# A change to a kernel

A Trainium2 kernel in raw Bass. Each change is traced through the code before it is run; then its result is given, and at the end why.

## The inputs

From the reference program:

~~~python
kernel_name = 'mk_gps_d1_gnn_r32_48c606'
~~~

The reference program's inputs, by name, type and shape:

~~~text
x: float32 [3125, 256]
src: int32 [50000]
dst: int32 [50000]
L0_gnn_W: float32 [256, 256]
L0_gnn_b: float32 [256]
L0_gnn_a_src: float32 [1, 8, 32]
L0_gnn_a_trg: float32 [1, 8, 32]
L0_mix_w_qkv: float32 [768, 256, 5]
L0_mix_bn_gamma: float32 [768]
L0_mix_bn_beta: float32 [768]
L0_mix_w_dw: float32 [768, 1, 5]
L0_mix_w_pw: float32 [768, 32, 1]
L0_mix_w_res: float32 [256, 512, 1]
L0_mix_b_res: float32 [256]
L0_ffn_Wr: float32 [256, 8]
L0_ffn_br: float32 [8]
L0_ffn_W1: float32 [8, 256, 256]
L0_ffn_b1: float32 [8, 256]
L0_ffn_g1: float32 [8, 256]
L0_ffn_be1: float32 [8, 256]
L0_ffn_m1: float32 [8, 256]
L0_ffn_v1: float32 [8, 256]
L0_ffn_W2: float32 [8, 256, 256]
L0_ffn_b2: float32 [8, 256]
L0_ffn_g2: float32 [8, 256]
L0_ffn_be2: float32 [8, 256]
L0_ffn_m2: float32 [8, 256]
L0_ffn_v2: float32 [8, 256]
L0_ffn_Wo: float32 [8, 256, 256]
L0_ffn_bo: float32 [8, 256]
~~~

## The kernel

This version passes the check below. Parts that the changes do not touch are left out, as marked.

~~~python
# ... lines 1 to 3 stand in the diff
import concourse.bass as bass
from concourse import mybir
F32 = mybir.dt.float32
F32R = mybir.dt.float32r
BF16 = mybir.dt.bfloat16
I32 = mybir.dt.int32
I16 = mybir.dt.int16
ALU = mybir.AluOpType
ACT = mybir.ActivationFunctionType
AX = mybir.AxisListType
P = 128
N = 3125
E = 50000
F = 256
KC = F // P
H = 8
DH = F // H
NT = -(-N // P)
LASTN = N - (NT - 1) * P
# ... lines 23 to 30 left out
NX = 8
# ... lines 32 to 55 left out
LOG_AT = 7
TARGETS_IN = 11
EARLY_NORMS = 13
PARTS = 3
XS = 4
BLOCKS = 7
BLOCK_TILES = [NT // BLOCKS + (i < NT % BLOCKS) for i in range(BLOCKS)]
FIRST_TILE = [sum(BLOCK_TILES[:b]) for b in range(BLOCKS)]
STEPS = [(e, i) for i in range(BLOCKS) for e in range(2)] + [(e, i) for e in range(2, NX) for i in range(BLOCKS)]
RAMP = 2 * BLOCKS
SHARE = RAMP + 1
FIRST_STEP = {e: STEPS.index((e, 0)) for e in range(NX)}
LAST_STEP = {e: STEPS.index((e, BLOCKS - 1)) for e in range(NX)}
SPLIT = {FIRST_STEP[e] - 2 + m: (e, m) for e in range(2, NX) for m in range(3)}
# ... lines 70 to 76 stand in the diff
TURNS = -(-NT // STRIPS)
MAXB = 512
# ... lines 79 to 84 stand in the diff
    if count > 0:
        eng.wait_ge(sem, count)
class Chain:
    def __init__(self, eng, sem):
        self.eng, self.sem, self.n = eng, sem, 0
    def link(self, ins):
        ins.then_inc(self.sem, 1)
        self.n += 1
        self.eng.wait_ge(self.sem, self.n)
def program(nc, a, out):
    with ExitStack() as ctx:
        def sb(name, shape, dt=F32):
            return ctx.enter_context(nc.sbuf_tensor(name, shape, dt))
        def sem(name):
            return ctx.enter_context(nc.semaphore(name))
        table = nc.dram_tensor("projected_rows", [NPAD, ROW], F32, kind="Internal").ap()
        dst16 = nc.dram_tensor("targets16", [NG * EG], I16, kind="Internal").ap()
        bank = [ctx.enter_context(nc.psum_tensor(f"bank{i}", [P, 512], F32)) for i in range(8)]
        b_q, b_k, b_v, b_o, b_z, b_hte = bank[:6]
        b_seg = bank[6:8]
        with ExitStack() as late:
            def late_sb(name, columns_, dt=F32R):
                return late.enter_context(nc.sbuf_tensor(name, [P, columns_], dt))
# ... lines 108 to 110 left out
            g3_all = late_sb("gates3", NT * STRIP, F32)
            gT3 = late_sb("gatesT", TURNS * P)
            bo_split = late_sb("bo_split", F)[:, :]
            late_sb("under_sums", (NT + 1 - 8) * ROW - NT * STRIP - TURNS * P - F, F32)
            frh_all = late_sb("frh", KC * NPAD)
            frl_all = late_sb("frl", KC * NPAD)
            ew_all = late_sb("ew", 2 * 2 * 3 * KC * F)
# ... lines 118 to 123 left out
        ew = ew_all[:, :].rearrange("p (i h m k f) -> p i h m k f", i=2, h=2, m=3, k=KC)
# ... lines 125 to 127 left out
        hidh = [hil[0:2], second_h]
        hidl = [hil[2:4], second_l]
        g3 = g3_all[:, :].rearrange("p (t r) -> p t r", r=STRIP)
        with ExitStack() as early_stack:
            def early_sb(name, columns_, dt=F32):
                return early_stack.enter_context(nc.sbuf_tensor(name, [P, columns_], dt))
# ... lines 134 to 138 left out
        FM = sb("feat_rows", [P, KC, NPAD])
        mixed = FM[:, :, :].rearrange("p c (t n) -> p t c n", n=P)
        ACC = sb("sums", [P, NT + 1, ROW])
# ... lines 142 to 213 left out
        gate = sb("gate", [P, NT, NX])
# ... lines 215 to 233 left out
        S = ohf[1][:, 0:2 * XP].rearrange("p (k n) -> p k n", k=KC)
# ... lines 235 to 242 left out
        nd = {k: nodes[:, i, :] for i, k in enumerate(names)}
        s = {}
        for names_ in (
# ... lines 246 to 257 left out
            "frh_ready frl_ready lg_mm sm_in sm_out gates g3_hi g3_in gt_tr gt_ready bo_clear bo_in bo_mm x2b ff_ready scaled rows_added",
            "w_hi w_lo h1_mm h1_r h1_hi h1_lo h2_mm h2_r h2_hi h2_lo y_mm y_add y_tile out_done out_act",
# ... lines 260 to 264 left out
        dstf = [sem(f"dstf{i}") for i in range(2)]
        x_back = [sem(f"x_back{i}") for i in range(2)]
        w_raw = [sem(f"w_raw{i}") for i in range(2)]
        def exps(par, chunks=EC):
            return b_seg[par][:, EXPS:EXPS + chunks * H].rearrange("p (c h) -> p c h", c=chunks)
        def rounds_of(t):
            if t == -1:
                return (0,), (1, 2)
            first_ = 3 * (t // 2 + 1)
            both = ((first_,), (first_ + 1,)) if t % 2 == 0 else ((first_ + 2,), ())
            return tuple(tuple(r for r in slot if r < ROUNDS) for slot in both)
        def round_of(r):
            pair, part = divmod(r, 3)
            start = 2 * pair * P
# ... lines 279 to 288 stand in the diff
            return bank[n % 2] if n < NT else bank[6 + (n - NT) % 2]
        def project_bank(t):
            return bank[2 + t % AHEAD]
        block = ctx.enter_context(nc.Block())
        @block.sync
        def _(sp):
            sp.dma_start(wT, a["WT"].rearrange("(c p) i -> p c i", p=P)).then_inc(s["w_in"], 16)
            full = (NT - 1) * P
            for part, t in zip(x_part, range(0, NT - 1, XT)):
                sp.dma_start(x_in[:, t:t + XT, 0:F], a["x"][t * P:(t + XT) * P, :].rearrange("(t p) f -> p t f", p=P)).then_inc(part, 16)
            sp.wait_ge(s["x_pad"], 1)
            sp.dma_start(x_in[0:LASTN, NT - 1, 0:F], a["x"][full:N, :]).then_inc(s["x_last"], 16)
            sp.wait_ge(s["edge_fill"], 2)
            whole = (NG - 1) * EG
# ... lines 303 to 319 left out
            def targets(g):
                edges = CHUNKS[g] * P
                need(sp, s["dstb_free"], g - 1)
# ... lines 323 to 332 left out
            def weights(e):
                for m, w in enumerate(("W1", "W2", "Wo")):
                    src = a[w][e:e + 1].rearrange("e (k p) f -> p (e k) f", p=P)
                    sp.dma_start(raw[e % 2][:, m], src).then_inc(w_raw[e % 2], 16)
            def rows_back(b):
                first_ = FIRST_TILE[b]
                whole_ = min(BLOCK_TILES[b], NT - 1 - first_)
                src = a["x"][first_ * P:(first_ + whole_) * P, :].rearrange("(t p) f -> p t f", p=P)
                sp.dma_start(xst[b % 2][:, 0:whole_, :], src).then_inc(x_back[b % 2], 16)
                if whole_ < BLOCK_TILES[b]:
# ... lines 343 to 353 left out
                    weights(0)
                    weights(1)
            sp.wait_ge(s["bo_clear"], 1)
            for q in range(STRIPS):
                for part in range(3):
                    row = q * STRIP + part * NX
                    sp.dma_start(bo_raw[row:row + NX, :], a["bo"]).then_inc(s["bo_in"], 16)
            for b in range(2, BLOCKS):
                sp.wait_ge(s["rows_added"], b - 1)
                rows_back(b)
            for e in range(2, NX):
                sp.wait_ge(s["w_hi"], 3 * (e - 1))
                sp.wait_ge(s["w_lo"], 3 * (e - 1))
# ... lines 367 to 373 stand in the diff
            sp.wait_ge(s["y_tile"], 1)
            store(sp, t - 2, 0, P, "out_done")
            sp.wait_ge(s["y_tile"], 3)
            store(sp, t, 0, EVEN_ROWS, "out_done")
            sp.wait_ge(s["out_done"], 16 * (NT - 1))
            sp.wait_ge(s["out_act"], 32)
        @block.gpsimd
        def _(pool):
            g = nc.gpsimd
            chain = Chain(pool, s["gchain"])
            g.memset(x_in[:, NT - 1, 0:F], 0.0).then_inc(s["x_pad"], 1)
            g.memset(ablk[:, :, :], 0.0).then_inc(s["ablk_zero"], 1)
            g.memset(ones[:, :], 1.0).then_inc(s["consts"], 1)
# ... lines 387 to 396 left out
            def gather(grp):
                slot, t = grp % SLOTS, grp - LEAD - MIX0
                need(pool, s["g_free"], grp - SLOTS + 1)
                need(pool, s["seg_ready"], grp - LEAD)
                for c in range(CHUNKS[grp]):
                    if c == 5:
                        need(pool, s["hte_ready"], grp - LEAD + 2)
# ... lines 404 to 416 left out
        def _(act):
# ... lines 418 to 426 left out
            for c in range(KC):
                for q in range(per_chunk):
                    h = c * per_chunk + q
                    rows = slice(q * DH, (q + 1) * DH)
                    ins = A.copy(ablk[rows, c, h:h + H + 1:H], acol[rows, c:c + 3:2])
# ... lines 432 to 444 left out
            def inverse_root(y, v, count):
                act.wait_ge(s["rsq_in"], count)
# ... lines 447 to 475 left out
            A.copy(S[:, 0, 0:F + 1], bank[0][:, 0:F + 1]).then_inc(s["s_copied"], 1)
            act.wait_ge(s["sym_tr"], 1)
            A.copy(S[:, 1, 0:F + 1], bank[1][:, 0:F + 1]).then_inc(s["s_copied"], 1)
# ... lines 479 to 490 left out
            def squares(t):
                for m in range(3):
# ... lines 493 to 495 left out
                    need(act, s["u_evac"], 3 * t + m - 1)
                    A.activation(spill[(3 * t + m) % 2], bank[m][:, :], ACT.Square, accum_out=sq3[t % 2][:, m:m + 1]).then_inc(s["u_evac"], 1)
            def epsilon(t):
                e = epsr[t % 2]
                act.wait_ge(s["fsq_ready"], t + 1)
                need(act, s["no2_ready"], t - 1)
# ... lines 502 to 508 left out
            def batch_norm(r):
                pair, chunks, _, cols = round_of(r)
                act.wait_ge(s["z_mm"], r + 1)
                for i, c in enumerate(chunks):
                    ins = A.activation(TT[pair % 2][:, c, 0:cols], b_z[:, i * 256:i * 256 + cols], ACT.Relu,
                                       bias=baff[:, 1, c:c + 1], scale=baff[:, 0, c:c + 1])
                ins.then_inc(s["z_evac"], 1)
            def mixed_out(t):
                act.wait_ge(s["r_mm"], t + 1)
                A.copy(mixed[:, t], b_o[:, 0:F].rearrange("p (c n) -> p c n", c=KC)).then_inc(s["mixed_ready"], 1)
            def norms(t):
                act.wait_ge(s["ft_ready"], t + 1)
                need(act, s["nf2_ready"], t)
                A.activation(nspill[:, 0:F].rearrange("p (c n) -> p c n", c=KC), mixed[:, t], ACT.Square,
                             accum_out=nd["nf2"][:, t:t + 1]).then_inc(s["nf2_ready"], 1)
# ... lines 524 to 535 stand in the diff
                A.activation(nd["rs"][:, tiles], nd["t1"][:, tiles], ACT.Exp, scale=-0.5).then_inc(s["rsq_out"], 1)
            exponentials(0)
            exponentials(1)
            act.wait_ge(s["rsq_in"], 4)
            chain.link(A.activation(tiny[:, 12:18], tiny[:, 6:12], ACT.Ln))
            A.activation(tiny[:, 18:24], tiny[:, 12:18], ACT.Exp, scale=-0.5).then_inc(s["rsq_out"], 1)
            act.wait_ge(s["baff_ready"], 1)
            for g in range(NG):
                t = g - MIX0
                if 0 <= t - 1 < NT:
                    out_features(t - 1)
                if 0 <= t < NT:
                    squares(t)
                if 1 <= g < NG - 1:
# ... lines 550 to 559 left out
                if g == NA + MIX0 + 1:
                    act.wait_ge(s["rsq_in"], 5)
                    scale_in(slice(0, NA))
# ... lines 563 to 565 left out
                if g == NT + MIX0:
                    act.wait_ge(s["rsq_in"], 6)
                    scale_in(slice(NA, NT))
# ... lines 569 to 578 left out
                if g == NT + MIX0 + 2:
# ... lines 580 to 583 left out
                    for tt in range(FIRST_TILE[2]):
                        scaled(tt)
                if g == NT + MIX0 + 3:
                    for tt in range(FIRST_TILE[2], NT):
# ... lines 588 to 592 left out
            def rstd(i):
                first_, n = PIECES[i]
                act.wait_ge(s["rstd_in"], i + 1)
                cols = slice(first_, first_ + n)
                chain.link(A.activation(nd["t2"][:, cols], nd["t1"][:, cols], ACT.Ln))
                A.activation(nd["rstd"][:, cols], nd["t2"][:, cols], ACT.Exp, scale=-0.5).then_inc(s["rstd_out"], 1)
            def norm2(i):
                first_, n = PIECES[i]
                act.wait_ge(s["xs2_in"], i + 1)
                for t in range(first_, first_ + n):
                    A.activation(ACC[:, t, 0:F].rearrange("p (c n) -> p c n", c=KC), mixed[:, t], ACT.Identity,
                                 bias=nd["nb"][:, t:t + 1], scale=nd["rstd"][:, t:t + 1]).then_inc(s["xs2_ready"], 1)
            def features2(t, n, half):
                act.wait_ge(s["tr2_done"], t + n)
                A.copy(FRH[:, :, t * P:(t + n) * P].rearrange("p k (t n) -> p k t n", n=P),
                       bank[6 + half][:, 0:n * F].rearrange("p (t k n) -> p k t n", k=KC, n=P)).then_inc(s["frh_ready"], n)
            def softmax(b):
                act.wait_ge(s["sm_in"], b + 1)
                tiles = slice(FIRST_TILE[b], FIRST_TILE[b] + BLOCK_TILES[b])
                A.activation(gate[:, tiles, :], gate[:, tiles, :], ACT.Exp).then_inc(s["sm_out"], 1)
            def hidden(n, layer):
                (e, b), par = STEPS[n], n % 2
                cols = columns(b)
                mm, done, hi, lo = (s[f"h{layer + 1}_{x}"] for x in ("mm", "r", "hi", "lo"))
                for m in range(KC):
                    act.wait_ge(mm, n * KC + m + 1)
                    if m == 0:
                        need(act, lo, n)
                    j = e * KC + m
                    A.activation(hid[layer][:, m, 0:cols], bank[2 * layer + m][:, 0:cols], ACT.Relu, bias=faff[:, 2 * layer + 1, j:j + 1],
                                 scale=faff[:, 2 * layer, j:j + 1]).then_inc(done, 1)
# ... lines 624 to 630 stand in the diff
                for half, (t, n) in enumerate(HALVES[b]):
                    features2(t, n, half)
            rstd(0)
            norm2(0)
            rstd(1)
            features2(*HALVES[0][0], 0)
            norm2(1)
            features2(*HALVES[0][1], 1)
            hidden(0, 0)
            rstd(2)
            norm2(2)
            features_of(1)
            total = NX * BLOCKS
            for n in range(total):
# ... lines 645 to 650 left out
                if n + 1 < total:
# ... lines 652 to 661 left out
                if n == SHARE - 2:
                    act.wait_ge(s["gates"], BLOCKS)
                    A.copy(g3[:, :, 0:NX].bitcast(F32R), gate[:, :, :])
                    A.copy(g3[:, :, 2 * NX:3 * NX].bitcast(F32R), gate[:, :, :])
                    act.wait_ge(s["bo_in"], 16 * 3 * STRIPS)
                    A.copy(bo_hi.bitcast(F32R), bo_raw).then_inc(s["g3_hi"], 1)
                if n == SHARE:
                    act.wait_ge(s["gt_tr"], 1)
                    A.copy(gT3[:, 0:4 * P], bank[6][:, 0:4 * P])
                    A.copy(gT3[:, 4 * P:6 * P], bank[7][:, 0:2 * P])
                    A.copy(gT3[0:STRIP, 6 * P:7 * P], bank[7][0:STRIP, 2 * P:3 * P]).then_inc(s["gt_ready"], 1)
            act.wait_ge(s["y_tile"], 2)
            store(act, NT - 2, 0, P, "out_act")
            act.wait_ge(s["y_tile"], 3)
            store(act, NT - 1, EVEN_ROWS, LASTN, "out_act")
        @block.tensor
        def _(pe):
            T = nc.tensor
            pe.wait_ge(s["idn"], 1)
            pe.wait_ge(s["wt_ready"], 1)
            for k in range(KC):
                for c in range(KC):
                    ins = T.transpose(b_hte[:, k * F + c * P:k * F + (c + 1) * P], wT[:, c, k * P:(k + 1) * P], ident[:, :])
            ins.then_inc(s["wt_mm"], 1)
            pe.wait_ge(s["wa_ready"], 2)
            for k in range(KC):
                for c in range(KC):
                    T.matmul(b_z[:, k * 2 * H:(k + 1) * 2 * H], wT[:, c, k * P:(k + 1) * P], ablk[:, c, :], start=(c == 0), stop=(c == KC - 1))
            for c in range(KC):
                ins = T.matmul(b_z[:, 64:64 + 2 * H], bcolb[:, c, :], ablk[:, c, :], start=(c == 0), stop=(c == KC - 1))
            ins.then_inc(s["wa_mm"], 1)
            def turn(n):
# ... lines 694 to 700 left out
                need(pe, s["fs_ready"], n - 1)
                for c in range(KC):
                    ins = T.transpose(turn_bank(n)[:, c * P:(c + 1) * P], x_in[:, t, c * P:(c + 1) * P], ident[:, :])
                ins.then_inc(s["tr_done"], 1)
            def project(t):
                pe.wait_ge(s["fs_ready"], t + 1)
                need(pe, s["hst_done"], t - AHEAD + 1)
                for c in range(KC):
                    ins = T.matmul(project_bank(t)[:, 0:HW], FM[:, c, t * P:(t + 1) * P], wx[:, c, :], start=(c == 0), stop=(c == KC - 1))
# ... lines 710 to 720 left out
            T.matmul(b_o[:, 0:F], avg[:, :], x_in[:, 0, 0:F], start=True, stop=True)
            for k in range(KC):
                ins = T.matmul(b_o[:, F + k:F + k + 1], x_in[:, 0, k * P:(k + 1) * P], avg[:, 0:1], start=True, stop=True)
# ... lines 724 to 727 left out
            T.transpose(b_hte[0:2, 0:P], mx2[:, 0:2], ident[:, :]).then_inc(s["cm_tr"], 1)
            pe.wait_ge(s["rng_ready"], 1)
            T.matmul(b_v[:, 0:4 * NG], ones[0:NG, :], rng_d, start=True, stop=True).then_inc(s["rng_mm"], 1)
            pe.wait_ge(s["cm_red"], 1)
            T.matmul(b_hte[:, 256:257], ones[0:2, :], mxr[:, :], start=True, stop=True).then_inc(s["cm_mm"], 1)
            def covariance(tiles):
                for t in tiles:
                    pe.wait_ge(s["shifted"], t + 1)
                    rows = P if t < NT - 1 else LASTN
                    for m in range(KC):
                        cols_ = slice(m * P, F + 1)
                        ins = T.matmul(bank[m][:, cols_], x_in[0:rows, t, m * P:(m + 1) * P], x_in[0:rows, t, cols_],
                                       start=(t == 0), stop=(t == NT - 1))
                return ins
            def spread():
                pe.wait_ge(s["w_mix"], 80)
                pe.wait_ge(s["s_copied"], 1)
                T.transpose(bank[1][:, 0:P], S[:, 0, P:F], ident[:, :]).then_inc(s["sym_tr"], 1)
                pe.wait_ge(s["s_copied"], 2)
                for m in range(KC):
                    for o, w in ((bank[2 + m][:, 0:512], slice(0, 512)), (bank[m][:, 0:256], slice(512, C2))):
                        for k in range(KC):
                            ins = T.matmul(o, S[:, k, m * P:(m + 1) * P], wqkv[:, k, w], start=(k == 0), stop=(k == KC - 1))
                ins.then_inc(s["sw_mm"], 1)
            def variances():
                pe.wait_ge(s["prod_ready"], 1)
                for c in range(MC):
                    for m in range(KC):
                        T.matmul(b_o[:, c:c + 1], prod[:, m, c * P:(c + 1) * P], ones[:, 0:1], start=(m == 0), stop=(m == KC - 1))
                    for m in range(KC):
                        ins = T.matmul(b_o[:, 8 + 2 * c:10 + 2 * c], wqkv[:, m, c * P:(c + 1) * P], dk[:, m, :], start=(m == 0), stop=(m == KC - 1))
# ... lines 759 to 763 left out
            def per_edge(g):
                par, w = g % 2, PARTS * H
                for c in range(CHUNKS[g]):
                    ins = T.matmul(b_hte[:, c * w:(c + 1) * w], ohT[par][:, c * P:(c + 1) * P], hsel[par][:, :], start=True, stop=True)
                return ins
            def targets(g):
                pe.wait_ge(s["win_ready"], g + 1)
                need(pe, s["zl_ready"], g)
                per_edge(g).then_inc(s["hte_ready"], 1)
            def sums_of(g):
                ch = CHUNKS[g]
                for c in range(ch):
                    ins = T.matmul(b_seg[g % 2][:, 0:ROW], oh[g % 2][:, c, :], G[g % SLOTS][:, c, :], start=(c == 0), stop=(c == ch - 1))
                return ins
            later = {}
            def more_targets(g):
                more = later[g] = pe.value_load(tab[0:1, g:g + 1, 1], min_val=0, max_val=NPAD // P)
                with pe.If(more > 0):
                    with pe.Fori(0, more) as w:
                        done = pe.snap(turns_a)
                        pe.wait_ge(s["xoT"], done + 1)
                        per_edge(g).then_inc(s["xhte"], 1)
                        pe.reg_add(turns_a, turns_a, 1)
            def more_sums(g):
                more = later.pop(g)
                with pe.If(more > 0):
                    with pe.Fori(0, more) as w:
                        done = pe.snap(turns_b)
                        pe.wait_ge(s["xoh"], done + 1)
                        sums_of(g).then_inc(s["xseg"], 1)
                        pe.reg_add(turns_b, turns_b, 1)
            def sums(g):
                pe.wait_ge(s["msg_ready"], g + 1)
                need(pe, s["acc_done"], g - 1)
                sums_of(g).then_inc(s["seg_ready"], 1)
            def channels(r):
# ... lines 800 to 802 left out
                need(pe, s["z_evac"], r)
                for i, c in enumerate(chunks):
                    for k in range(KC):
                        ins = T.matmul(b_z[:, i * 256:i * 256 + cols], wqkv[:, k, c * P:(c + 1) * P], FM[:, k, start:start + cols],
                                       start=(k == 0), stop=(k == KC - 1))
                ins.then_inc(s["z_mm"], 1)
            def u_rows(t):
                pe.wait_ge(s["z_evac"], 3 * (t // 2 + 1))
                need(pe, s["o_ready"], t)
                need(pe, s["u_evac"], 3 * t)
                for m in range(3):
                    for h in range(2):
                        c = 2 * m + h
                        ins = T.matmul(bank[m][:, h * 256:(h + 1) * 256], TT[t // 2 % 2][:, c, t % 2 * P:(t % 2 + 1) * P], ip[:, 0:c + 2:c + 1, :], start=True, stop=True)
                    ins.then_inc(s["u_mm"], 1)
            def out_features(t):
                pe.wait_ge(s["o_ready"], t + 1)
                need(pe, s["mixed_ready"], t)
                for c in range(4):
                    ins = T.transpose(b_o[:, c * P:(c + 1) * P], qbuf[t % 2][:, c * P:(c + 1) * P], ident[:, :])
                ins.then_inc(s["o_tr"], 1)
            def mixed_out(t):
                pe.wait_ge(s["oT_ready"], t + 1)
                for c in range(4):
                    half, src = divmod(c, 2)
                    ins = T.matmul(b_o[:, 0:F], oT[:, c * P:(c + 1) * P], wres[:, 2 * src + half, :], start=(c == 0), stop=(c == 3))
# ... lines 829 to 842 left out
            for g in range(1, NG):
# ... lines 844 to 853 left out
                if g == NG - 1:
                    pe.wait_ge(s["mx_tr"], 1)
                    T.transpose(b_hte[0:1, 0:P], mx2[:, 0:1], ident[:, :]).then_inc(s["mx_mm"], 1)
                    pe.wait_ge(s["mx_red"], 1)
                    T.matmul(b_hte[:, 256:257], ones[0:1, :], mxr[0:1, :], start=True, stop=True).then_inc(s["mx_mm"], 1)
# ... lines 859 to 867 left out
            def turn2(t, n, half, b):
                pe.wait_ge(s["xs2_ready"], t + n)
                need(pe, s["frl_ready"], FIRST_TILE[b])
                if half == 1:
                    need(pe, s["sm_in"], b)
                for j in range(n):
                    for c in range(KC):
                        ins = T.transpose(bank[6 + half][:, j * F + c * P:j * F + (c + 1) * P], ACC[:, t + j, c * P:(c + 1) * P], ident[:, :])
                ins.then_inc(s["tr2_done"], n)
            def scores(b):
                pe.wait_ge(s["frl_ready"], FIRST_TILE[b] + BLOCK_TILES[b])
                if b == 0:
                    pe.wait_ge(s["wr_lo"], 1)
                for j, t in enumerate(tiles_of(b)):
                    rows = slice(t * P, (t + 1) * P)
                    o = bank[7][:, j * 2 * NX:(j + 1) * 2 * NX]
                    for k in range(KC):
                        T.matmul(o, FRH[:, k, rows], wr2[:, k, :], start=(k == 0), stop=False)
                    for k in range(KC):
                        ins = T.matmul(o[:, 0:NX], FRL[:, k, rows], wrh[:, k, :], start=False, stop=(k == KC - 1))
                ins.then_inc(s["lg_mm"], 1)
            def split_product(out_, lh, ll, rh, rl, k):
                T.matmul(out_, lh, rh, start=(k == 0), stop=False)
                T.matmul(out_, lh, rl, start=False, stop=False)
                return T.matmul(out_, ll, rh, start=False, stop=(k == KC - 1))
# ... lines 893 to 895 left out
            def first(n):
                e, b = STEPS[n]
                cols, par = columns(b), e % 2
                start = FIRST_TILE[b] * P
# ... lines 900 to 902 left out
                need(pe, s["h1_r"], n * KC)
                for lo, hi in parts:
                    if e == 0:
                        pe.wait_ge(s["frl_ready"], -(-(start + hi) // P))
                    nodes_ = slice(start + lo, start + hi)
                    for m in range(KC):
                        w = slice(m * P, (m + 1) * P)
                        for k in range(KC):
                            ins = split_product(bank[m][:, lo:hi], ew[:, par, 0, 0, k, w], ew[:, par, 1, 0, k, w],
                                                FRH[:, k, nodes_], FRL[:, k, nodes_], k)
                        if hi == cols:
                            ins.then_inc(s["h1_mm"], 1)
            def second(n):
                (e, b), par = STEPS[n], n % 2
                cols = columns(b)
                if b == 0:
                    weights(e, 1)
                pe.wait_ge(s["h1_hi"], n + 1)
                pe.wait_ge(s["h1_lo"], n + 1)
                need(pe, s["h2_r"], n * KC)
                for m in range(KC):
                    w = slice(m * P, (m + 1) * P)
                    for k in range(KC):
# ... lines 926 to 942 stand in the diff
                for i in range(TURNS):
                    rows = min(P, NT * STRIP - i * P)
                    ins = T.transpose(bank[6 + i // 4][0:rows, i % 4 * P:(i % 4 + 1) * P], flat[:, i * P:i * P + rows], ident[:, :])
                ins.then_inc(s["gt_tr"], 1)
# ... lines 947 to 956 stand in the diff
                    turn2(t, n, half, b)
            turns_of(0)
            first(0)
            scores(0)
            total = NX * BLOCKS
            for n in range(total):
                b, odd = divmod(n, 2)
                if n + 1 < total:
                    first(n + 1)
                if odd and b + 1 < BLOCKS:
# ... lines 967 to 982 stand in the diff
            link = Chain(dve, s["vchain"]).link
            def newton(y, v, tmp):
                link(V.tensor_tensor(tmp, y, y, ALU.mult))
                link(V.tensor_tensor(tmp, tmp, v, ALU.mult))
                link(V.tensor_scalar(tmp, tmp, -0.5, 1.5, ALU.mult, ALU.add))
                link(V.tensor_tensor(y, y, tmp, ALU.mult))
            def mean_and_variance():
                mean, var, d = mv[:, :, 0], mv[:, :, 1], nd["t2"]
                V.tensor_tensor(d, stats[:, :, 1], stats[:, :, 4], ALU.subtract)
                V.tensor_tensor(mean, stats[:, :, 1], stats[:, :, 4], ALU.add)
                link(V.tensor_tensor(var, stats[:, :, 2], stats[:, :, 5], ALU.add))
                V.tensor_tensor(d, d, d, ALU.mult)
                V.tensor_scalar(mean, mean, 0.5, None, ALU.mult)
# ... lines 996 to 1010 left out
            for n, part in enumerate(x_part):
                dve.wait_ge(part, 16)
# ... lines 1013 to 1094 left out
            def shift(tiles):
                for t in tiles:
# ... lines 1097 to 1137 left out
            def window(g):
# ... lines 1139 to 1141 left out
                need(dve, s["win_ready"], g)
# ... lines 1143 to 1151 left out
            def scores(g):
                ch, par = CHUNKS[g], g % 2
                z = zed[par][:, 0:ch, :]
                dve.wait_ge(gath[g % SLOTS], sum(16 * CHUNKS[i] for i in range(g % SLOTS, g + 1, SLOTS)))
# ... lines 1156 to 1160 left out
                with dve.If(more > 0):
                    V.memset(dcur[:, 0:1], 0.0)
                    with dve.Fori(1, more + 1) as w:
                        done = dve.snap(turns_a)
# ... lines 1165 to 1176 left out
                        dve.wait_ge(s["xhte"], done + 1)
# ... lines 1178 to 1192 left out
            def largest_weights(g):
                par = g % 2
                parts = [(P, slice(0, EC))] if CHUNKS[g] == EC else [(P, slice(0, REST)), (PART, slice(REST, REST + 1))]
                for rows, cs in parts:
                    ins = V.tensor_tensor(mxe[0:rows, cs, :], mxe[0:rows, cs, :], exps(par)[0:rows, cs, :], ALU.max)
# ... lines 1198 to 1204 left out
            def accumulate(g, tile):
                for part, mask in ((tile, above), (tile + 1, below)):
                    rows = ACC[:, bass.ds(part, 1), :].rearrange("p a f -> p (a f)")
                    ins = V.scalar_tensor_tensor(out=rows, in0=b_seg[g % 2][:, 0:ROW], scalar=mask[:, g:g + 1], in1=rows, op0=ALU.mult, op1=ALU.add)
# ... lines 1209 to 1213 left out
            def collect(g):
                ch, par = CHUNKS[g], g % 2
                tile, more = tile_of.pop(g), more_of.pop(g)
                need(dve, s["acc_done"], g)
                dve.wait_ge(s["seg_ready"], g + 1)
                accumulate(g, tile).then_inc(s["acc_done"], 1)
                with dve.If(more > 0):
                    V.memset(dcur[:, 0:1], 0.0)
                    with dve.Fori(1, more + 1) as w:
                        done = dve.snap(turns_b)
# ... lines 1224 to 1232 left out
                        dve.wait_ge(s["xseg"], done + 1)
# ... lines 1234 to 1254 left out
            for m in range(KC):
                V.tensor_tensor(prod[:, m, 0:512], wqkv[:, m, 0:512], bank[2 + m][:, 0:512], ALU.mult)
                ins = V.tensor_tensor(prod[:, m, 512:C2], wqkv[:, m, 512:C2], bank[m][:, 0:C2 - 512], ALU.mult)
            ins.then_inc(s["prod_ready"], 1)
            for q in range(P // 32):
                rows = slice(q * 32, (q + 1) * 32)
                V.tensor_tensor(ip[rows, 1:MC + 1, q * 32:(q + 1) * 32], wpw[rows],
                                mixvec[rows, 2, :][:, :, None].broadcast_to([32, MC, 32]), ALU.mult)
# ... lines 1263 to 1310 left out
            def with_bias(t):
                V.scalar_tensor_tensor(out=mixed[:, t], in0=mixed[:, t], scalar=nd["rs"][:, t:t + 1], in1=bres[:, :].rearrange("p (c n) -> p c n", c=KC),
                                       op0=ALU.mult, op1=ALU.add).then_inc(s["ft_ready"], 1)
            def add_rows(b):
                n = BLOCK_TILES[b]
                partial = FIRST_TILE[b] + n == NT
                m = mixed[:, FIRST_TILE[b]:FIRST_TILE[b] + n]
                dve.wait_ge(s["scaled"], FIRST_TILE[b] + n)
                dve.wait_ge(x_back[b % 2], 16 * (b // 2 + 1 + partial))
                V.tensor_tensor(m, m, xst[b % 2][:, 0:n, :].rearrange("p t (c n) -> p t c n", c=KC), ALU.add).then_inc(s["rows_added"], 1)
            def scale_in(tiles):
                dve.wait_ge(s["no2_ready"], tiles.stop)
                V.tensor_scalar(nd["t0"][:, tiles], nd["no2"][:, tiles], MIN_NORM ** 2, None, ALU.max).then_inc(s["rsq_in"], 1)
            def scale_out(tiles):
                rs, fsq = nd["rs"][:, tiles], nd["fsq"][:, tiles]
                newton(rs, nd["t0"][:, tiles], nd["t1"][:, tiles])
# ... lines 1327 to 1330 left out
                dve.wait_ge(s["mixed_ready"], tiles.stop)
            for g in range(1, NG):
                t = g - MIX0
                if g == NT + MIX0 + 1:
                    scale_in(slice(NA, NT))
# ... lines 1336 to 1363 left out
                if g == NA + MIX0 + 1:
                    scale_in(slice(0, NA))
                if g == NA + MIX0 + 2:
                    dve.wait_ge(s["rsq_out"], 5)
                    scale_out(slice(0, NA))
# ... lines 1369 to 1371 left out
                if g == NT + MIX0 + 1:
# ... lines 1373 to 1377 left out
                    scale_out(slice(NA, NT))
# ... lines 1379 to 1396 left out
            def split_weights(e, m):
                dve.wait_ge(s["w_hi"], 3 * e + m + 1)
                V.tensor_tensor(ew[:, e % 2, 1, m], raw[e % 2][:, m], ew[:, e % 2, 0, m].bitcast(F32), ALU.subtract).then_inc(s["w_lo"], 1)
# ... lines 1400 to 1407 left out
            def weights_of(tiles):
                link(V.tensor_scalar(winv[:, tiles, :], ACC[:, tiles, F:ROW], guard[:, 0:1], None, ALU.add))
                V.reciprocal(winv[:, tiles, :], winv[:, tiles, :]).then_inc(s["winv_ready"], 1)
            weights_of(slice(0, BLOCK_TILES[0]))
            def node_rows(i):
                first_, n = PIECES[i]
                ts = slice(first_, first_ + n)
# ... lines 1415 to 1418 left out
                m = mixed[:, ts]
                dve.wait_ge(s["rows_added"], b + 1)
                link(V.tensor_tensor(m, m, ACC[:, ts, 0:F].rearrange("p t (c n) -> p t c n", c=KC), ALU.add))
            def statistics(i):
                first_, n = PIECES[i]
                cols = slice(first_, first_ + n)
                for t in range(first_, first_ + n):
                    ins = V.bn_stats(stats[:, t, :], mixed[:, t])
# ... lines 1427 to 1431 left out
            def rstd(i):
                first_, n = PIECES[i]
                cols = slice(first_, first_ + n)
# ... lines 1435 to 1438 left out
            def rest_rows(t, n, half):
                dve.wait_ge(s["frh_ready"], t + n)
                rows = slice(t * P, (t + n) * P)
                V.tensor_tensor(FRL[:, :, rows].rearrange("p k (t n) -> p k t n", n=P), bank[6 + half][:, 0:n * F].rearrange("p (t k n) -> p k t n", k=KC, n=P),
                                FRH[:, :, rows].bitcast(F32).rearrange("p k (t n) -> p k t n", n=P), ALU.subtract).then_inc(s["frl_ready"], n)
            def softmax_in(b):
                n = BLOCK_TILES[b]
                g_ = gate[:, FIRST_TILE[b]:FIRST_TILE[b] + n, :]
                dve.wait_ge(s["lg_mm"], b + 1)
                link(V.tensor_reduce(g_, bank[7][:, 0:n * 2 * NX].rearrange("p (t h e) -> p t e h", h=2, e=NX), AX.X, ALU.add))
                link(V.tensor_tensor(g_, g_, brb[:, None, :].broadcast_to([P, n, NX]), ALU.add))
                link(V.tensor_reduce(gred[:, 0:n], g_, AX.X, ALU.max))
                V.tensor_tensor(g_, g_, gred[:, 0:n, None].broadcast_to([P, n, NX]), ALU.subtract).then_inc(s["sm_in"], 1)
            def softmax_out(b):
                n = BLOCK_TILES[b]
                g_ = gate[:, FIRST_TILE[b]:FIRST_TILE[b] + n, :]
                dve.wait_ge(s["sm_out"], b + 1)
                link(V.tensor_reduce(gred[:, 0:n], g_, AX.X, ALU.add))
                link(V.reciprocal(gred[:, 0:n], gred[:, 0:n]))
                link(V.tensor_tensor(g_, g_, gred[:, 0:n, None].broadcast_to([P, n, NX]), ALU.mult))
                V.sem_inc(s["gates"], 1)
            def rest_of(n, layer):
                cols, par = columns(STEPS[n][1]), n % 2
# ... lines 1462 to 1493 stand in the diff
            node_rows(0)
            statistics(0)
            node_rows(1)
            rstd(0)
            statistics(1)
            split_weights(0, 2)
            rstd(1)
            rest_rows(*HALVES[0][0], 0)
            weights_of(slice(BLOCK_TILES[0], NT))
            rest_rows(*HALVES[0][1], 1)
            split_weights(1, 0)
            node_rows(2)
            statistics(2)
            rest_of(0, 0)
            rstd(2)
            softmax_in(0)
            rest_rows_of(1)
            total = NX * BLOCKS
            for n in range(total):
                b, odd = divmod(n, 2)
                if odd and b + 1 < BLOCKS:
                    softmax_in(b + 1)
                if n + 1 < total:
# ... lines 1517 to 1522 stand in the diff
                    split_weights(1, n + 1)
                if n in SPLIT:
                    split_weights(*SPLIT[n])
                if not odd and 0 < b < BLOCKS - 1:
                    rest_rows_of(b + 1)
                if odd and b + 1 < BLOCKS:
                    softmax_out(b + 1)
                if odd and b + 2 < BLOCKS:
# ... lines 1531 to 1545 stand in the diff
    def cols(v):
        return v.reshape(NX, KC, P).transpose(2, 0, 1).reshape(P, NX * KC)
    def chunked(v):
        return v.reshape((2, 4, 3, 32) + v.shape[1:]).swapaxes(1, 2).swapaxes(0, 1)
    def per_partition(v):
        return chunked(v).reshape(MC, P).T
    whole = (NG - 1) * EG
    tail = {k + "_t": g(k)[whole:whole + LASTE // P * P].reshape(LASTE // P, P).T for k in ("src", "dst")}
    arrays = {
        **tail,
        "x": g("x"), "src": g("src"), "dst": g("dst"),
        "src_l": g("src")[:whole].reshape(NG - 1, EC, P).transpose(2, 0, 1),
        "dst_l": g("dst")[:whole].reshape(NG - 1, EC, P).transpose(2, 0, 1),
        "WT": g("L0_gnn_W").T, "b": g("L0_gnn_b"), "bcol": g("L0_gnn_b").reshape(KC, P).T,
        "acol": np.concatenate([g("L0_gnn_a_src").reshape(KC, P).T, g("L0_gnn_a_trg").reshape(KC, P).T], axis=1),
        "wqkv": chunked(g("L0_mix_w_qkv")[:, :, 2]).reshape(C2, F).T,
# ... lines 1562 to 1564 left out
        "wres": g("L0_mix_w_res")[:, :, 0].T, "b_res": g("L0_mix_b_res"),
# ... lines 1566 to 1570 left out
def kernel(**inputs):
    import concourse.bacc as bacc
    from concourse.bass_utils import run_bass_kernel_spmd
# ... lines 1574 to 1580 left out
~~~

## The check

Each version is built for the chip and then run in the instruction-level simulator with its race detector on. The run must end, and the outputs must be finite and agree with the reference within bounds. A version can fail by a data race, a semaphore race, a deadlock, NaN or inf, wrong values, a read of memory that it has not written, or a refusal by the build. The simulator fills memory that was never written with NaN and refuses most reads of bytes that still belong to an earlier tile.

## Change 1, to the kernel above

~~~diff
--- before.py
+++ after.py
@@ -1,3 +1,4 @@
+import itertools
 import math
 from contextlib import ExitStack
 import numpy as np
@@ -70,7 +71,14 @@
 HALVES = [[(t, min(2, FIRST_TILE[b] + BLOCK_TILES[b] - t)) for t in range(FIRST_TILE[b], FIRST_TILE[b] + BLOCK_TILES[b], 2)]
           for b in range(BLOCKS)]
 NA = 16
-PAIRS = [range(t, min(t + 2, NT)) for t in range(0, NT, 2)]
+QUADS = [[[t for t in (start + q, start + 4 + q) if t < NT] for q in range(2)]
+         for octet in range(0, NT, 8) for start in (octet, octet + 2) if start < NT]
+QUADS = [[tiles for tiles in quad if tiles] for quad in QUADS]
+SHARE_SUMS, SHARE_TILES = [0], [0]
+for quad in QUADS:
+    SHARE_SUMS.append(SHARE_SUMS[-1] + len(quad))
+    SHARE_TILES.append(SHARE_TILES[-1] + sum(map(len, quad)))
+WIDE = SHARE + len(QUADS) + 1
 PIECES = HALVES[0] + list(zip(FIRST_TILE[1:], BLOCK_TILES[1:]))
 STRIP = 32
 STRIPS = P // STRIP
@@ -79,6 +87,12 @@
 def columns(b):
     left = N - FIRST_TILE[b] * P
     return min(BLOCK_TILES[b] * P, left + left % 2)
+def pieces(n):
+    tiles = list(range(BLOCK_TILES[STEPS[n][1]]))
+    return [tiles[i:i + 1] for i in range(len(tiles))] if n >= 0 else [tiles[i:i + 2] for i in range(0, len(tiles), 2)]
+PIECES_TO = [0]
+for step in range(len(STEPS)):
+    PIECES_TO.append(PIECES_TO[-1] + len(pieces(step)))
 def cut(start, size):
     return slice(start, start + size) if isinstance(start, int) else bass.ds(start, size)
 def need(eng, sem, count):
@@ -279,10 +293,10 @@
             return pair, range(2 * part, 2 * part + 2), start, min(2 * P, NPAD - start)
         def tiles_of(b):
             return range(FIRST_TILE[b], FIRST_TILE[b] + BLOCK_TILES[b])
-        def outputs_of(b):
-            for j in range(-(-columns(b) // P)):
-                size = min(P, columns(b) - j * P)
-                yield j, slice(j * P, j * P + size), bank[4 + j // 2][0:size, (j % 2) * F:(j % 2 + 1) * F]
+        def output_of(n, i, j):
+            size = min(P, columns(STEPS[n][1]) - j * P)
+            y = bank[4 + (i if n >= WIDE else i % 2)][0:size, 0:2 * F]
+            return slice(j * P, j * P + size), y
         def store(eng, t, lo, hi, signal):
             eng.dma_start(out[t * P + lo:t * P + hi, :].rearrange("n (c f) -> n c f", c=KC), mixed[lo:hi, t]).then_inc(s[signal], 16)
         def turn_bank(n):
@@ -367,7 +381,7 @@
                 weights(e)
             full = (NX - 1) * BLOCKS
             for b in range(BLOCKS - 1):
-                sp.wait_ge(s["y_add"], full + b + 1)
+                sp.wait_ge(s["y_add"], PIECES_TO[full + b + 1])
                 for t in tiles_of(b):
                     store(sp, t, 0, P, "out_done")
             t = NT - 1
@@ -524,12 +538,13 @@
             def scaled(t):
                 A.activation(mixed[:, t], mixed[:, t], ACT.Identity, scale=nd["ff"][:, t:t + 1]).then_inc(s["scaled"], 1)
             def split_weights(e, m):
-                ends = ("h1_mm", KC), ("h2_mm", KC), ("y_mm", 1)
                 act.wait_ge(w_raw[e % 2], 48 * (e // 2 + 1))
                 if e < 2:
                     act.wait_ge(s["g_free"], NG - 3)
                 else:
-                    act.wait_ge(s[ends[m][0]], ends[m][1] * (LAST_STEP[e - 2] + 1))
+                    done = LAST_STEP[e - 2] + 1
+                    signal, count = (("h1_mm", KC * done), ("h2_mm", KC * done), ("y_mm", PIECES_TO[done]))[m]
+                    act.wait_ge(s[signal], count)
                 A.copy(ew[:, e % 2, 0, m], raw[e % 2][:, m]).then_inc(s["w_hi"], 1)
             def scale_in(tiles):
                 chain.link(A.activation(nd["t1"][:, tiles], nd["t0"][:, tiles], ACT.Ln))
@@ -624,7 +639,7 @@
                 if layer == 0:
                     need(act, s["h2_mm"], (n - 1) * KC)
                 else:
-                    need(act, s["y_mm"], n - 1)
+                    need(act, s["y_mm"], PIECES_TO[max(n - 1, 0)])
                 act.wait_ge(done, n * KC + KC)
                 A.copy(hidh[layer][par][:, :, 0:cols], hid[layer][:, :, 0:cols]).then_inc(hi, 1)
             def features_of(b):
@@ -926,17 +941,30 @@
                         ins = split_product(bank[2 + m][:, 0:cols], ew[:, e % 2, 0, 1, k, w], ew[:, e % 2, 1, 1, k, w],
                                             hidh[0][par][:, k, 0:cols], hidl[0][par][:, k, 0:cols], k)
                     ins.then_inc(s["h2_mm"], 1)
-            def third(n):
+            def third(n, chosen):
                 (e, b), par = STEPS[n], n % 2
                 if b == 0:
                     weights(e, 2)
                 pe.wait_ge(s["h2_hi"], n + 1)
                 pe.wait_ge(s["h2_lo"], n + 1)
-                need(pe, s["y_add"], n)
-                for j, nodes_, y in outputs_of(b):
-                    for k in range(KC):
-                        ins = split_product(y, hidh[1][par][:, k, nodes_], hidl[1][par][:, k, nodes_], ew[:, e % 2, 0, 2, k, :], ew[:, e % 2, 1, 2, k, :], k)
-                ins.then_inc(s["y_mm"], 1)
+                if n == WIDE:
+                    pe.wait_ge(s["x2b"], SHARE_SUMS[-1])
+                for i in chosen:
+                    tiles = pieces(n)[i]
+                    if n < WIDE:
+                        need(pe, s["y_add"], PIECES_TO[n] + max(i - 1, 0))
+                    else:
+                        need(pe, s["y_add"], PIECES_TO[n - 1] + (min(i + 1, len(pieces(n - 1))) if n > WIDE else len(pieces(n - 1))))
+                    for j in tiles:
+                        nodes_, y = output_of(n, i, j)
+                        w = ew[:, e % 2, :, 2, :, :]
+                        lh, ll = hidh[1][par], hidl[1][par]
+                        high = y.rearrange("p (q f) -> p q f", q=2)
+                        T.matmul(high, lh[:, 0, nodes_], w[:, :, 0, :], start=True, stop=False)
+                        T.matmul(y[:, 0:F], ll[:, 0, nodes_], w[:, 0, 0, :], start=False, stop=False)
+                        T.matmul(y[:, 0:F], ll[:, 1, nodes_], w[:, 0, 1, :], start=False, stop=False)
+                        ins = T.matmul(high, lh[:, 1, nodes_], w[:, :, 1, :], start=False, stop=True)
+                    ins.then_inc(s["y_mm"], 1)
             def gates_turned():
                 flat = g3_all[:, :]
                 pe.wait_ge(s["g3_in"], 1)
@@ -947,10 +975,14 @@
             def shares(i):
                 if i == 1:
                     pe.wait_ge(s["gt_ready"], 1)
-                for t in PAIRS[i - 1]:
-                    need(pe, s["x2b"], t - 1)
+                need(pe, s["x2b"], SHARE_SUMS[i - 1])
+                for part, q in itertools.product(range(2), range(2)):
+                    tiles = (QUADS[i - 1] + [[]])[q]
+                    if part >= len(tiles):
+                        continue
+                    t = tiles[part]
                     row = t % STRIPS * STRIP
-                    T.matmul(bank[6 + t % 2][:, 0:F], gT3[row:row + STRIP, t // STRIPS * P:(t // STRIPS + 1) * P],
+                    T.matmul(bank[6 + q][:, part * F:(part + 1) * F], gT3[row:row + STRIP, t // STRIPS * P:(t // STRIPS + 1) * P],
                              bo_split[row:row + STRIP, :], start=True, stop=True).then_inc(s["bo_mm"], 1)
             def turns_of(b):
                 for half, (t, n) in enumerate(HALVES[b]):
@@ -967,16 +999,18 @@
                     scores(b + 1)
                 if n == 0:
                     turns_of(1)
+                if 2 <= n < WIDE + 2 and len(pieces(n - 2)) > 2:
+                    third(n - 2, range(2, len(pieces(n - 2))))
                 second(n)
                 if not odd and 0 < b < BLOCKS - 1:
                     turns_of(b + 1)
                 if n >= 1:
-                    third(n - 1)
+                    third(n - 1, range(2) if n - 1 < WIDE else range(len(pieces(n - 1))))
                 if n == SHARE:
                     gates_turned()
-                if SHARE < n <= SHARE + len(PAIRS):
+                if SHARE < n <= SHARE + len(QUADS):
                     shares(n - SHARE)
-            third(total - 1)
+            third(total - 1, range(len(pieces(total - 1))))
         @block.vector
         def _(dve):
             V = nc.vector
@@ -1462,32 +1496,35 @@
                 dve.wait_ge(s[f"h{layer + 1}_hi"], n + 1)
                 V.tensor_tensor(hidl[layer][par][:, :, 0:cols], hid[layer][:, :, 0:cols], hidh[layer][par][:, :, 0:cols].bitcast(F32),
                                 ALU.subtract).then_inc(s[f"h{layer + 1}_lo"], 1)
-            def add_outputs(n):
+            def add_outputs(n, chosen):
                 e, b = STEPS[n]
-                dve.wait_ge(s["y_mm"], n + 1)
-                need(dve, s["y_add"], n)
-                for j, nodes_, y in outputs_of(b):
-                    t = FIRST_TILE[b] + j
-                    rows = nodes_.stop - nodes_.start
-                    m = mixed[0:rows, t]
-                    ins = V.scalar_tensor_tensor(out=m, in0=y.rearrange("p (c n) -> p c n", c=KC), scalar=gate[0:rows, t, e:e + 1], in1=m,
-                                                 op0=ALU.mult, op1=ALU.add)
-                    if n == len(STEPS) - 1:
-                        ins.then_inc(s["y_tile"], 1)
-                if n < len(STEPS) - 1:
-                    ins.then_inc(s["y_add"], 1)
+                need(dve, s["y_add"], PIECES_TO[n] + chosen[0] if len(chosen) else 0)
+                for i in chosen:
+                    tiles = pieces(n)[i]
+                    dve.wait_ge(s["y_mm"], PIECES_TO[n] + i + 1)
+                    for j in tiles:
+                        nodes_, y = output_of(n, i, j)
+                        t = FIRST_TILE[b] + j
+                        rows = nodes_.stop - nodes_.start
+                        m = mixed[0:rows, t]
+                        high, low_ = (y[:, q * F:(q + 1) * F].rearrange("p (c n) -> p c n", c=KC) for q in range(2))
+                        link(V.scalar_tensor_tensor(out=m, in0=high, scalar=gate[0:rows, t, e:e + 1], in1=m, op0=ALU.mult, op1=ALU.add))
+                        ins = V.scalar_tensor_tensor(out=m, in0=low_, scalar=gate[0:rows, t, e:e + 1], in1=m, op0=ALU.mult, op1=ALU.add)
+                    ins.then_inc(s["y_tile"] if n == len(STEPS) - 1 else s["y_add"], 1)
             def split_gates():
                 dve.wait_ge(s["g3_hi"], 1)
                 V.memset(g3[:, :, 3 * NX:STRIP], 0.0)
                 V.tensor_tensor(g3[:, :, NX:2 * NX], gate[:, :, :], g3[:, :, 0:NX], ALU.subtract)
                 link(V.tensor_scalar(bo_hi, bo_hi, keep[:, 0:1], None, ALU.mult))
                 V.scalar_tensor_tensor(out=bo_split, in0=bo_raw, scalar=low[:, 0:1], in1=bo_hi, op0=ALU.mult, op1=ALU.add).then_inc(s["g3_in"], 1)
-            def add_shares(i):
-                dve.wait_ge(s["y_add"], SHARE + i)
-                for t in PAIRS[i - 1]:
-                    dve.wait_ge(s["bo_mm"], t + 1)
-                    V.tensor_tensor(mixed[:, t], mixed[:, t], bank[6 + t % 2][:, 0:F].rearrange("p (c n) -> p c n", c=KC), ALU.add).then_inc(s["x2b"], 1)
-                dve.wait_ge(s["x2b"], PAIRS[i - 1].stop)
+            def add_shares(i, added):
+                quad = QUADS[i - 1]
+                dve.wait_ge(s["y_add"], added)
+                dve.wait_ge(s["bo_mm"], SHARE_TILES[i])
+                for q, tiles in enumerate(quad):
+                    m = mixed[:, tiles[0]:tiles[-1] + 1:STRIPS]
+                    V.tensor_tensor(m, m, bank[6 + q][:, 0:len(tiles) * F].rearrange("p (t c n) -> p t c n", c=KC, n=P), ALU.add).then_inc(s["x2b"], 1)
+                dve.wait_ge(s["x2b"], SHARE_SUMS[i])
             def rest_rows_of(b):
                 for half, (t, n) in enumerate(HALVES[b]):
                     rest_rows(t, n, half)
@@ -1517,6 +1554,8 @@
                     rest_of(n + 1, 0)
                 if n == 0:
                     softmax_out(0)
+                if 2 <= n < WIDE + 2 and len(pieces(n - 2)) > 2:
+                    add_outputs(n - 2, range(2, len(pieces(n - 2))))
                 if odd and b + 2 < BLOCKS:
                     statistics(b + 3)
                 if n < 2:
@@ -1531,15 +1570,15 @@
                     rstd(b + 3)
                 rest_of(n, 1)
                 if n >= 1:
-                    add_outputs(n - 1)
+                    add_outputs(n - 1, range(2) if n - 1 < WIDE else range(len(pieces(n - 1))))
                 if not odd and b + 2 < BLOCKS:
                     add_rows(b + 2)
                     node_rows(b + 3)
                 if n == SHARE - 1:
                     split_gates()
-                if SHARE < n <= SHARE + len(PAIRS):
-                    add_shares(n - SHARE)
-            add_outputs(total - 1)
+                if SHARE < n <= SHARE + len(QUADS):
+                    add_shares(n - SHARE, PIECES_TO[n - 1] + 2)
+            add_outputs(total - 1, range(len(pieces(total - 1))))
 def _layout(i):
     def g(name):
         return np.asarray(i[name])
~~~

### Trace

1. The hunks in order.
 - Import of `itertools`.
 - `PAIRS` becomes `QUADS`, `SHARE_SUMS`, `SHARE_TILES`, `WIDE`.
 - `pieces` and `PIECES_TO` are added.
 - `outputs_of` becomes `output_of`: one tile per 512-column bank, in banks 4 to 7.
 - The SP store waits on `y_add` in pieces.
 - ACT `split_weights` and `hidden` wait on `y_mm` in pieces.
 - PE `third` takes chosen pieces and widens the product to 512 columns.
 - `shares` writes two tiles per bank in banks 6 and 7 (`bo_mm`, `x2b`).
 - The PE loop splits `third` over two trips.
 - DVE `add_outputs` and `add_shares` take the same form, and the DVE loop follows.

2. Constants. NT = 25, so `BLOCK_TILES` = 4,4,4,4,3,3,3 and `FIRST_TILE` = 0,4,8,12,16,19,22. There are 56 steps; SHARE = 15. Octets 0, 8 and 16 give two quads each: [[0,4],[1,5]], [[2,6],[3,7]] and so on. Octet 24 gives [[24]], since 25 is filtered out and start 26 is past the end. Hence 7 quads, `SHARE_SUMS` ends 12,13, `SHARE_TILES` ends 24,25, WIDE = 23. In `pieces`, `n >= 0` always holds, so every piece is one tile. Does a piece ever put two tiles in one `y`? That pairing branch is never taken, so no. `PIECES_TO` goes 0,4,8,...; its last entry is 200.

3. The new product. `w = ew[:, e % 2, :, 2, :, :]` is [P, h, k, f], so `w[:, :, 0, :]` is [P, 2, 256], 512 moving columns. The Trainium skill gives 512 columns per matmul and one 2 KiB bank per output; `y` is exactly one bank. The first matmul has start=True over all 512 columns. Two low-part matmuls then add to columns 0:256 and the last adds k=1 to all 512. So columns 0:256 hold hi·whi + lo·whi, and 256:512 hold hi·wlo. The sum equals the old `split_product` over both k. The last tile has 310 − 256 = 54 rows, as before. Every column read was written.

4. Bank reuse before WIDE. Bank is 4 + i % 2. For step n, pieces 0 and 1 need `y_add` ≥ `PIECES_TO[n]`, meaning every earlier piece is drained. Piece 2 (bank 4) needs +1, so piece 0 is read; piece 3 (bank 5) needs +2. Could DVE post these out of order? Each piece contains a `link`, which waits on its own completion, and all increments come from DVE, so counts are prefixes. Closed.

5. Bank reuse from WIDE. For n > 23, piece i needs `PIECES_TO[n - 1] + min(i + 1, len)`: the same bank's reader in step n−1. If step n−1 had 3 pieces and step n has 4, bank 7's last reader is older still, hence already counted. At n = 23 the wait covers all of step 22, and `x2b` ≥ 13 covers the share reads of banks 6 and 7. DVE's last `add_shares` is at trip 22; PE's `third(23)` is at trip 24.

6. Loop order and deadlock. PE trip n runs `first(n+1)`, perhaps `scores`, `third(n-2, 2..)`, `second(n)`, perhaps `turns_of`, `third(n-1, 0..1)`. DVE trip n runs `rest_of(n+1, 0)`, `add_outputs(n-2, 2..)`, `rest_of(n, 1)`, `add_outputs(n-1, 0..1)`.
 - Trip 2: `third(0, 2..3)` needs `y_add` 1 then 2, which DVE posts at the end of trip 1. DVE then waits `y_mm` 3 and 4, posted there.
 - Trip 24: the guard n < 25 lets `third(22, 2..)` run, before `third(23, all)`.
 - Trip 25: the guard fails; `third(24, all)` runs.
 - The end: `third(55)` on its own needs step 54's adds, which DVE does at trip 55.
 No PE wait looks forward in DVE's program.

7. Hidden buffers. `hidh[1][par]` for step n overwrites what `third(n-2)` reads, now in two trips. ACT waits `PIECES_TO[n-1]`, all pieces through n−2. PE issues those before `second(n)`, so ACT does not block their issue. `hidl[1]` is written by DVE after `h2_hi` n+1, which follows that ACT wait. Closed.

8. Weights. Does the delay of step 12's last piece clash with expert 2? `SPLIT` has (2,2) at 14; `LAST_STEP[0]` = 12, so ACT waits `y_mm` ≥ `PIECES_TO[13]`. That piece is issued in PE trip 14 right after `first(15)`, which needs `h1_r` only through step 14. No cycle follows with ACT's split in trip 14. ACT's call line is left out. m=0 and m=1 keep their counts.

9. Shares, PE side. `shares(1)` waits `gt_ready`; `shares(i)` waits `x2b` ≥ `SHARE_SUMS[i-1]`. Row tile is t % 4 · 32. The Trainium skill warns that different row tiles must not write one PSUM bank together. In quad 1 tiles 0 and 4 use row 0 and bank 6, while 1 and 5 use row 32 and bank 7. Each bank sees one row tile per quad, and the `x2b` wait separates quads. A second start=True in a bank clears bits, not data, and nothing accumulates afterwards, so tile 0's half survives.

10. Shares, DVE side. `bo_mm` ≥ 4, 8, ..., 24, 25 matches one increment per matmul. The slice `mixed[:, 0:5:4]` names tiles 0 and 4, shape [P, 2, 2, 128], and the bank view matches. Three free dimensions already occur in `add_rows`. For quad 7 the slice is 24:25:4, and `(QUADS[6] + [[]])[1]` is empty, so PE skips it. `added` = `PIECES_TO[n-1] + 2` is exactly what DVE has posted by then, and it covers earlier writes to `mixed`. The closing wait, `SHARE_SUMS[i]`, orders later adds.

11. `add_outputs` twice updates one `mixed` tile. The skill warns that same-engine read-after-write on VectorE needs a semaphore; `link(...)` around the first supplies it. Across steps, `need(dve, s["y_add"], PIECES_TO[n] + chosen[0] ...)` covers the previous expert's update of the tile. Each instruction has one PSUM input.

12. Tail. SP waits `PIECES_TO[50]` to `PIECES_TO[55]` and the last step increments `y_tile` per tile: 1, 2, 3 for tiles 22, 23, 24. The gates for block b come from `softmax_out`, which precedes the first add of that block.

13. Weighing. No place gave a fault. The riskiest access is the split `third` reusing banks 4 and 5 across trips, closed by `PIECES_TO[n] + max(i - 1, 0)`; next is the widened use of banks 6 and 7, closed by `pe.wait_ge(s["x2b"], SHARE_SUMS[-1])`. The forecast is a pass, with residual doubt in left-out lines.

Verdict before the run: it passes the check (chance of passing: 87 in 100).

### Result

The version passed the check. It also gave the right result on a Trainium2 chip.

## Why change 1 passed

A near version failed with a data race:

~~~text
RaceCondition: Single-core race (core 0)
WRITE(ew) without proper synchronization with prior op READ(ew) which is PE instruction #2246, but this WRITE is only synchronized with PE instructions through #2245.
Prior Instruction I-9143 :  PE Matmult wait:S[y_add]>=45 out=[dt.float32@bank4_set:[[512, 54], [1, 512]]] in=[dt.float32r@ew_set+1024:[[6144, 128], [1536, 2], [1, 256]], dt.float32r@even0_set+256:[[1024, 128], [1, 54]]] start_tensor_calc=True stop_tensor_calc=False tile_size=(128, 64) tile_position=(0, 0) 
[cut]
~~~

From that version to this one:

~~~diff
--- before.py
+++ after.py
@@ -539,10 +539,11 @@
                 A.activation(mixed[:, t], mixed[:, t], ACT.Identity, scale=nd["ff"][:, t:t + 1]).then_inc(s["scaled"], 1)
             def split_weights(e, m):
-                ends = ("h1_mm", KC), ("h2_mm", KC), ("y_mm", 1)
                 act.wait_ge(w_raw[e % 2], 48 * (e // 2 + 1))
                 if e < 2:
                     act.wait_ge(s["g_free"], NG - 3)
                 else:
-                    act.wait_ge(s[ends[m][0]], ends[m][1] * (LAST_STEP[e - 2] + 1))
+                    done = LAST_STEP[e - 2] + 1
+                    signal, count = (("h1_mm", KC * done), ("h2_mm", KC * done), ("y_mm", PIECES_TO[done]))[m]
+                    act.wait_ge(s[signal], count)
                 A.copy(ew[:, e % 2, 0, m], raw[e % 2][:, m]).then_inc(s["w_hi"], 1)
             def scale_in(tiles):
~~~

The place where the near version broke was the reuse of `ew` once `y_mm` began to count tiles instead of steps. This version converts the wait: `("y_mm", PIECES_TO[done])`. For expert 2, `LAST_STEP[0]` is 12, so `done` is 13 and the wait is for 47.

The near version kept `("y_mm", 1)` and waited for 13, a value met by the first piece of step 3. The reader in its message fits step 12, piece 2: `y_add` ≥ 44 + 1 = 45, bank 4, 54 rows, and `ew` offset 1024, which is half 0, m = 2. PE issues that piece in trip 14 just after `first(15)`, and `SPLIT` puts `(2, 2)` at trip 14.

The writing instruction is cut off. It is likely ACT's `A.copy(ew[:, e % 2, 0, m], ...)`. PE #2245 is likely the end of `first(15)`, which ACT had already waited for.

Before the change the factor 1 was right, because `third` incremented `y_mm` once per step. The deciding rule comes from the code: a semaphore threshold is counted in its producer's increments. The message confirms the missing order. What the near version does on a chip was not run.

The trace in hindsight. The forecast was right. Step 8 decided it: it took `y_mm` ≥ `PIECES_TO[13]`, placed step 12's last piece in PE trip 14 after `first(15)`, and found neither overwrite nor cycle. The final weighing ranked the `y_add` bank reuse as riskiest, while the near failure sat on the wait of step 8.

Recounted: 7 quads, WIDE 23, `PIECES_TO[13]` 47, last entry 200, `bo_mm` 24 then 25, `y_add` + 1 and + 2 for pieces 2 and 3.

Step 8 rested partly on ACT's left-out call line for `split_weights`; the pass settles that the build and simulator accept its place. The pass, with the right result on the chip, also settles the doubt about left-out lines for these runs.

To carry over. When a change makes a producer increment a semaphore per tile instead of per step, recount every wait on it, including waits by another engine that guard buffer reuse such as a weight overwrite. Check the last reader, split into a later loop trip, against the new threshold.
